# Causal cross-attention, then gated feed-forward with ternary weights and quantised tokens

A Trainium2 kernel in raw Bass, and a series of changes to it. Each change is traced through the code, then its result is given.

The kernel normalises 896 tokens in seven tiles, runs causal cross-attention over eight batch pairs, adds the result to the tokens, and applies a gated feed-forward with ternary weights and rounded token codes. PE writes most of its products, as numbered jobs, into the four PSUM banks `MI`, and scores and gate products into `SC`; ScalarE and VectorE copy the jobs out. `misc_written` counts finished jobs, and one `misc_read` semaphore per bank counts reads, so that `take_bank` reuses a bank only after its previous job was read and `wait_read` waits for a given job's copy. Pool builds the constants, normalises, widens keys and rounds, while the sync and ScalarE queues load the inputs. Work is issued slot by slot on each engine, and only semaphores order one engine against another.

## The inputs

The reference program's inputs, by name, type and shape:

~~~text
x: float32 [16, 56, 256]
ctx_512: float32 [16, 1500, 64]
L0_xattn_Wq: float32 [256, 256]
L0_xattn_Wkv_expand: float32 [512, 64]
L0_xattn_Wout: float32 [256, 256]
L0_ffn_w_gate: float32 [1024, 256]
L0_ffn_w_up: float32 [1024, 256]
L0_ffn_w_down: float32 [256, 1024]
~~~

## The kernel

This version passes the check below. Parts that the changes do not touch are left out, as marked.

~~~python
from contextlib import ExitStack
from concourse import mybir
F32, BF16, F16 = mybir.dt.float32, mybir.dt.bfloat16, mybir.dt.float16
ALU = mybir.AluOpType
ACT = mybir.ActivationFunctionType
AX_X = mybir.AxisListType.X
P = 128
EPS = 1e-5
NEG = -3.0e38
MAGIC = 1.5 * 2.0 ** 23
CODED = MAGIC + 0x4600
NT_SLOT0 = 8
GU0 = NT_SLOT0
HT0 = GU0 + 2
DN0 = HT0 + 1
OP_SLOTS = [3, 4, 5, 6, 7, 8, 9]
AMAX_SLOTS = [4, 5, 6, 7, 8, 10, 11]
XQ_SLOTS = [5, 6, 7, 8, 10, 12, 13]
LN1_SLOTS = {-1: [1, 2], 0: [3], 1: [4], 2: [5], 3: [6]}
ABS_SLOTS = {(1, 'vector'): [0], (2, 'scalar'): [1], (3, 'scalar'): [2]}
MEAN_SLOTS = [2, 3, 4]
ROUND_SLOTS = [3, 3, 4, 4, 5, 5]
SIGN_SLOTS = [4, 4, 5, 5, 6, 6]
WARM_PRODUCTS = 9
WARM_MORE = {('wkvT', 1): 3, ('ctxT', 0): 1}
X_PARTS = [(0, 1), (1, 3), (3, 7)]
SYNC_LOADS = ['x0', 'ctx0', 'ctx1', 'x1', 'x2', 'f0', 'wo0', 'f1', 'f2']
ACT_LOADS = ['wkv0', 'ctx2', 'ctx3', 'wq0', 'tables']
K_FIRST, K_REST, K_ALL = (0, 1), (1, 4), (0, 4)
MISC_JOBS = {-1: [('wkvT', 0), ('wkvT', 1), ('ctxT', 0), ('wqT', 0), ('k', 0, K_FIRST, (0, 1)), ('xT', 0), ('q', 0, 1), ('ctxT', 1)],
             0: [('k', 0, K_REST, (0,)), ('k', 1, K_ALL, (0,)), ('k', 0, K_REST, (1,)), ('k', 1, K_ALL, (1,)),
                 ('xT', 1), ('q', 1, 2), ('v', 0), ('v', 2)],
             1: [('xT', 2), ('xT', 3), ('q', 2, 4)],
             2: [('v', 1), ('v', 3)],
             3: [('woT', 0), ('xT', 4), ('xT', 5), ('q', 4, 6)],
             4: [('xT', 6)],
             5: [('q', 6, 8)]}
VECTOR_READS = [('wkvT', 1), ('ctxT', 0), ('k', 0, K_FIRST, (0, 1)), ('k', 0, K_REST, (1,))]
SUB_BEHIND = {0: 2, 1: 2}
KEY_GROUPS = [[(1, 2), (2, 4)], [(0, 2), (2, 4)]]
WIDENINGS = {0: [(0, 0, 0), (0, 1, 0), (0, 0, 1), (0, 1, 1)],
             2: [(1, 0, 0), (1, 1, 0)],
             3: [(1, 0, 1), (1, 1, 1)]}
ROUNDER = [('gpsimd', 'gpsimd'), ('gpsimd', 'gpsimd'), ('gpsimd', 'gpsimd'), ('gpsimd', 'gpsimd'), ('gpsimd', 'gpsimd'),
           ('gpsimd', 'gpsimd'), ('vector', 'gpsimd')]
FINISHER = ['gpsimd', 'gpsimd', 'gpsimd', 'gpsimd', 'gpsimd', 'vector', 'vector']
def xattn_ffn(nc, x, ctx_512, wq, wkv, wout, w_gate, w_up, w_down, out):
    B, S, C = x.shape
    L = ctx_512.shape[2]
    I = w_gate.shape[0]
    HD = 16
    R = 3
    NB = 4
    NH = C // HD
    T = B * S
    NT = T // P
    HALVES = C // P
    NP = B // 2
    PJ = NP // 2
    Q = 64
    RH = Q // HD
    HV = HD + 1
    CT = 2 * 2 * S
    KT = PJ * 2 * S
    VB = 4
    NC8 = I // P
    GC = 512
    NG = I // GC
    HC = GC // P
    WN = I * C
    WF = WN // P
    PIECE = 1024
    NPIECE = WF // PIECE
    SCALE = float(HD) ** -0.5
    assert T % P == 0 and S <= Q and HALVES == 2 and NG == 2 and KT <= 512 and NT == 7 and L == Q and NP == GU0
    SLOTS = DN0 + NT
    OP_AT = {s: t for t, s in enumerate(OP_SLOTS)}
    AMAX_AT = {s: t for t, s in enumerate(AMAX_SLOTS)}
# ... lines 79 to 81 left out
    DV = 1
    assert [t for s in sorted(LN1_SLOTS) for t in LN1_SLOTS[s]] == list(range(DV, NT)) and max(LN1_SLOTS) <= OP_SLOTS[0]
    K_JOBS = [job for s in sorted(MISC_JOBS) for job in MISC_JOBS[s] if job[0] == "k"]
    Q_JOBS = [job for s in sorted(MISC_JOBS) for job in MISC_JOBS[s] if job[0] == "q"]
# ... lines 86 to 90 left out
    def ht_halves(t):
        return [("ht", t, 0), ("ht", t, 1)] if t == NT - 1 else [("ht", t, None)]
    misc_no = {job: n for n, job in enumerate(misc[-1])}
    for s in range(SLOTS):
# ... lines 95 to 101 left out
        for job in at_jobs + tr_jobs + misc[s] + op_jobs + pv_jobs + at_last + ht_jobs + dn_jobs:
            misc_no[job] = len(misc_no)
    def reader(job):
        return "vector" if job in VECTOR_READS else "scalar"
    with ExitStack() as ctx:
        def sb(name, shape, dt=F32):
            return ctx.enter_context(nc.sbuf_tensor(name, shape, dt))
        def sem(name):
            return ctx.enter_context(nc.semaphore(name))
# ... lines 111 to 166 left out
        SC = ctx.enter_context(nc.psum_tensor("sc", [P, 4, 512], F32))
        MI = [ctx.enter_context(nc.psum_tensor(f"bank{i}", [P, 512], F32)) for i in range(NB)]
# ... lines 169 to 201 left out
        def rounded(t, c):
            e = ROUNDER[t][c]
            return hint_ready[e, c], sum(ROUNDER[i][c] == e for i in range(t + 1))
        def wait_read(eng, *jobs):
            for bank in range(NB):
                counts = [misc_no[j] // NB + 1 for j in jobs if misc_no[j] % NB == bank]
                if counts:
                    eng.wait_ge(misc_read[bank], max(counts))
        def misc_read_at(job):
            return misc_read[misc_no[job] % NB], misc_no[job] // NB + 1
        def finished(t):
            if FINISHER[t] == "vector":
                return misc_read_at(("dn", t))
            return o_ready, FINISHER[:t + 1].count("gpsimd")
        CONSTS = ["ident", "minus_half", "head_mask", "sel", "causal", "ident_h"]
        def const(eng, name):
            eng.wait_ge(const_ready, CONSTS.index(name) + 1)
        def x_part(t):
            return next(i for i, (a, b) in enumerate(X_PARTS) if a <= t < b)
        def widen(eng, ops, c, hf, g):
            j0, j1 = KEY_GROUPS[c][g]
            cols = slice(2 * S * j0, 2 * S * j1)
            n = 2 * S * (j1 - j0)
            const(eng, "head_mask")
            wait_read(eng, *[job for job in K_JOBS if job[1] == c and job[2][0] <= j0 < job[2][1] and hf in job[3]])
            ops.tensor_tensor(k_wide[:, c, hf, :, cols], kT[:, c, hf, None, cols].to_broadcast([P, RH, n]),
                              head_mask[:, 0:RH, None].to_broadcast([P, RH, n]),
                              ALU.mult).then_inc(kw_ready[c][g], 1)
        x_v = x.rearrange("b s c -> (b s) c").rearrange("(t p) c -> p t c", p=P)
        out_v = out.rearrange("b s c -> (b s) c").rearrange("(t p) c -> p t c", p=P)
        def round_h(eng, ops, engine, t, c):
            if ROUNDER[t][c] != engine:
                return
            eng.wait_ge(r_ready, t + 1)
            if t >= 2:
                eng.wait_ge(misc_written, misc_no[("ht", t - 2, None)] + 1)
            ops.tensor_scalar(h_int[:, t % 2, c, :], h_sb[:, t % 3, GC * c:GC * c + GC], r_tok[:, 1, t:t + 1], CODED,
                              ALU.mult, ALU.add).then_inc(hint_ready[engine, c], 1)
        block = ctx.enter_context(nc.Block())
        def load(eng, name):
            kind, i = (name[:-1], int(name[-1])) if name[-1].isdigit() else (name, 0)
            if kind == "x":
                a, b = X_PARTS[i]
                eng.dma_start(x_sb[:, a:b, :], x_v[:, a:b, :]).then_inc(x_in[i], 16)
            elif kind == "ctx":
                eng.dma_start(ctx_sb[S // 2 * i:S // 2 * i + S // 2, :, :],
                              ctx_512[i::4, 0:S, :].rearrange("b (k e) l -> k b (e l)", e=2)).then_inc(ctx_in, 16)
            elif kind == "wkv":
                eng.dma_start(wkv_sb[:, :, :], wkv.rearrange("(p o) c -> p o c", o=4)).then_inc(wkv_in, 16)
            elif kind == "wq":
                eng.dma_start(wq_sb[:, :, :], wq.rearrange("(o p) c -> p o c", p=P)).then_inc(wq_in, 16)
            elif kind == "wo":
                eng.dma_start(wo_sb[:, :, :], wout.rearrange("(o p) c -> p o c", p=P)).then_inc(wo_in, 16)
            else:
                w = (w_gate, w_up, w_down)[i]
                eng.dma_start(wf_sb[:, i, :].rearrange("p (a c) -> p a c", c=w.shape[1]),
                              w.rearrange("(a p) c -> p a c", p=P)).then_inc(wf_in[i], 16)
        def read_misc(eng, copy, job):
            n = misc_no[job]
            kind, i = job[0], job[1]
            bank = MI[n % NB]
            eng.wait_ge(misc_written, n + 1)
            if kind == "wkvT":
                last = copy(wkvT[:, :].rearrange("l (p o) -> l o p", o=4)[:, 2 * i:2 * i + 2, :],
                            bank[:, 0:2 * P].rearrange("l (o p) -> l o p", o=2))
            elif kind == "ctxT":
                last = copy(ctxT[:, KT // 2 * i:KT // 2 * i + KT // 2].rearrange("l (k e) -> l e k", e=2),
                            bank[:, 0:KT // 2].rearrange("l (e k) -> l e k", e=2))
            elif kind == "k" and job[2] == K_FIRST:
                const(eng, "head_mask")
                for hf in job[3]:
                    last = nc.vector.tensor_tensor(k_wide[:, i, hf, :, 0:2 * S],
                                                   bank[:, None, 2 * S * hf:2 * S * hf + 2 * S].to_broadcast([P, RH, 2 * S]),
                                                   head_mask[:, 0:RH, None].to_broadcast([P, RH, 2 * S]), ALU.mult)
            elif kind == "k":
                (j0, j1), hfs = job[2:]
                width = 2 * S * (j1 - j0)
                last = copy(kT[:, i, hfs[0]:hfs[-1] + 1, 2 * S * j0:2 * S * j1],
                            bank[:, 0:len(hfs) * width].rearrange("p (i k) -> p i k", i=len(hfs)))
            elif kind in ("wqT", "woT"):
                last = copy((wqT if kind == "wqT" else woT)[:, :, :],
                            bank[:, :].rearrange("p (i o) -> p i o", i=HALVES))
            elif kind == "xT":
                last = copy(xnT[:, :, P * i:P * i + P], bank[:, 0:C].rearrange("p (i o) -> p i o", i=HALVES))
            elif kind == "q":
                p0, p1 = job[1:]
                last = copy(qT[:, :, 2 * p0:2 * p1, 0:S],
                            bank[:, 0:2 * CT * (p1 - p0) // 2].rearrange("p (i b q) -> p i b q", i=HALVES, q=S), scale=SCALE)
            elif kind == "v":
                eng.wait_ge(pads_ready, 1)
                for par in range(2):
                    last = copy(v_wide[:, VB * i:VB * i + VB, :, HV * par:HV * par + HD],
                                bank[:, :].rearrange("p (b h d) -> p b h d", b=VB, d=HD),
                                scale=parity_mask[:, par:par + 1])
            elif kind == "mean":
                last = copy(w_scale[:, i:i + 1], bank[:, 0:1], bias=EPS)
            elif kind == "tr":
                if i >= 2:
                    eng.wait_ge(misc_written, misc_no[("pv", i - 2)] + 1)
                n0 = 4 * 2 * S * job[2]
                last = nc.scalar.activation(pT[:, i % 2, n0:n0 + 4 * 2 * S].rearrange("p (m b q) -> p m b q", m=4, b=2),
# ... lines 303 to 309 left out
            elif kind == "ht":
                if i >= 2:
                    eng.wait_ge(misc_written, misc_no[("dn", i - 2)] + 1)
                c0, c1 = (0, NC8) if job[2] is None else (HC * job[2], HC * job[2] + HC)
                codes = bank[:, :].bitcast(F16)[:, 0:P * (c1 - c0)]
# ... lines 315 to 330 left out
        def _(pool):
            def done(ins):
                ins.then_inc(const_ready, 1)
            def diagonal(ap, base, cols):
                return nc.gpsimd.affine_select(out=ap, in_=ap, compare_op=ALU.not_equal, fill=1.0, base=base,
                                               pattern=[[-1, cols]], channel_multiplier=1)
            own = sem("pool_chain")
            n = [0]
            def link(ins):
                n[0] += 1
                ins.then_inc(own, 1)
                pool.wait_ge(own, n[0])
            link(nc.gpsimd.memset(ident[:, :], 0.0))
            done(diagonal(ident[:, :], 0, P))
            done(nc.gpsimd.memset(minus_half[:, :], -0.5))
            link(nc.gpsimd.memset(head_mask[:, :], 1.0))
            link(nc.gpsimd.affine_select(out=head_mask[:, :], in_=head_mask[:, :], compare_op=ALU.is_ge, fill=0.0,
                                         base=0, pattern=[[-HD, 2 * RH]], channel_multiplier=1))
            link(nc.gpsimd.affine_select(out=head_mask[:, :], in_=head_mask[:, :], compare_op=ALU.is_ge, fill=0.0,
                                         base=HD - 1, pattern=[[HD, 2 * RH]], channel_multiplier=-1))
            done(nc.gpsimd.tensor_tensor(head_mask[:, 0:RH], head_mask[:, 0:RH], head_mask[:, RH:2 * RH], ALU.add))
            link(nc.gpsimd.memset(sel[:, :], 0.0))
            link(diagonal(sel[:, :], 0, Q))
            done(diagonal(sel[:, :], -Q, Q))
            link(nc.gpsimd.memset(causal[:, :], 0.0))
            link(nc.gpsimd.affine_select(out=causal[0:Q, :], in_=causal[0:Q, :], compare_op=ALU.is_ge, fill=NEG,
                                         base=0, pattern=[[-1, S]], channel_multiplier=1))
            done(nc.gpsimd.affine_select(out=causal[Q:, :], in_=causal[Q:, :], compare_op=ALU.is_ge, fill=NEG,
                                         base=0, pattern=[[-1, S]], channel_multiplier=1))
            const(pool, "causal")
            link(nc.gpsimd.memset(ident_h[:, :], 0.0))
            done(diagonal(ident_h[:, :], 0, P))
            def moments_to_factors(i):
                pool.wait_ge(mv_ready, i + 1)
                nc.gpsimd.tensor_scalar(veps[:, i:i + 1], mv[:, i:i + 1, 1], 1.0, EPS,
                                        ALU.mult, ALU.add).then_inc(veps_ready, 1)
                nc.gpsimd.tensor_scalar(negm[:, i:i + 1], mv[:, i:i + 1, 0], -1.0, 1.0,
                                        ALU.mult, ALU.mult).then_inc(negm_ready, 1)
            def power(i):
                pool.wait_ge(veps_ready, i + 1 - DV)
                nc.gpsimd.tensor_tensor(rstd[:, i:i + 1], veps[:, i:i + 1], minus_half[:, 0:1],
                                        ALU.pow).then_inc(rstd_ready, 1)
            def normalise(i, t, dst, ready):
                pool.wait_ge(negm_ready, i + 1 - DV)
                pool.wait_ge(rstd_ready, i + 1 - DV)
                nc.gpsimd.tensor_scalar(dst, x_sb[:, t, :], negm[:, i:i + 1], rstd[:, i:i + 1],
                                        ALU.add, ALU.mult).then_inc(ready, 1)
            def first_layer_norm(s):
                for t in LN1_SLOTS.get(s, []):
                    moments_to_factors(t)
                    power(t)
                    if t >= 4:
                        pool.wait_ge(misc_written, misc_no[("xT", t - 4)] + 1)
                    normalise(t, t, xn_sb[:, t % 4, :], xn_ready)
            for t in range(DV):
                pool.wait_ge(veps_first, t + 1)
                nc.gpsimd.tensor_tensor(rstd[:, t:t + 1], veps[:, t:t + 1], minus_half[:, 0:1],
                                        ALU.pow).then_inc(rstd_first, 1)
            first_layer_norm(-1)
            def widen_k(s):
                for c, hf, g in WIDENINGS.get(s, []):
                    widen(pool, nc.gpsimd, c, hf, g)
            def second_variance(s):
                if s in OP_AT:
                    moments_to_factors(NT + OP_AT[s])
            def second_rstd(s):
                if s in OP_AT:
                    power(NT + OP_AT[s])
            def second_layer_norm(s):
                if s in OP_AT:
                    t = OP_AT[s]
                    if t >= 2:
                        pool.wait_ge(y_amax_ready, t - 1)
                        pool.wait_ge(yint_ready, t - 1)
                    normalise(NT + t, t, y_sb[:, t % 2, :], yn_ready)
            def round_tokens(s):
                if s in AMAX_AT:
                    t = AMAX_AT[s]
                    pool.wait_ge(y_ready, t + 1)
                    if t >= 2:
                        pool.wait_ge(misc_written, misc_no[("xqT", t - 2)] + 1)
                    nc.gpsimd.tensor_scalar(y_int[:, t % 2, :], y_sb[:, t % 2, :], r_tok[:, 0, t:t + 1], CODED,
                                            ALU.mult, ALU.add).then_inc(yint_ready, 1)
            def round_weights(s):
                for i in range(3 * NPIECE):
                    if s == ROUND_SLOTS[i]:
                        w, c = divmod(i, NPIECE)
                        pool.wait_ge(w_inv_ready, w + 1)
                        piece = wf_sb[:, w, PIECE * c:PIECE * c + PIECE]
                        nc.gpsimd.tensor_scalar(piece, piece, w_inv[:, w:w + 1], MAGIC, ALU.mult,
                                                ALU.add).then_inc(w_int_ready, 1)
            def round_gated(s, c):
                t = s - GU0
                if 0 <= t < NT:
                    round_h(pool, nc.gpsimd, "gpsimd", t, c)
            def add_residual(s):
                t = s - DN0
                if 0 <= t < NT and FINISHER[t] != "vector":
                    wait_read(pool, ("dn", t))
                    nc.gpsimd.tensor_tensor(o_sb[:, t, :], o_sb[:, t, :], x_sb[:, t, :],
                                            ALU.add).then_inc(o_ready, 1)
# ... lines 432 to 448 left out
        def _(act):
            def load_tables(function):
                nc.scalar.activation(table_out[:, :], table_in[:, :], function)
            for name in ACT_LOADS:
# ... lines 453 to 455 left out
                else:
                    load(act, name)
            def copy(dst, src, scale=1.0, bias=0.0):
                return nc.scalar.activation(dst, src, ACT.Copy, scale=scale, bias=bias)
            for job in misc[-1]:
                if reader(job) == "scalar":
                    read_misc(act, copy, job)
            def read_misc_banks(s, first, last):
                jobs = [job for job in misc[s] if reader(job) == "scalar"]
                for job in jobs[first:last]:
                    read_misc(act, copy, job)
            def read_attention(u):
                if 0 <= u < NP:
                    read_misc(act, copy, ("aT", u))
            def exponentials(s):
                u = s - 1
                if 0 <= u < NP:
                    read_misc(act, copy, ("tr", u, 0))
                    read_misc(act, copy, ("tr", u, 1))
                if u == NP - 1:
                    load_tables(ACT.Silu)
            def sum_magnitudes(s):
                for w in ABS_SLOTS.get((s, "scalar"), []):
                    act.wait_ge(wf_in[w], 16)
                    nc.scalar.activation(tern[:, w, :], wf_sb[:, w, :], ACT.Abs,
                                         accum_out=asum[:, w:w + 1]).then_inc(asum_ready[w], 1)
            def ternary_signs(s):
                for i in range(3 * NPIECE):
                    if s == SIGN_SLOTS[i]:
                        act.wait_ge(w_int_ready, i + 1)
                        w, c = divmod(i, NPIECE)
                        cols = slice(PIECE * c, PIECE * c + PIECE)
                        nc.scalar.activation(tern[:, w, cols], wf_sb[:, w, cols], ACT.Sign,
                                             bias=minus_magic[:, :]).then_inc(tern_ready, 1)
            def silu_gate(s, c):
                t = s - GU0
                if 0 <= t < NT:
                    act.wait_ge(gu_scale_ready, t + 1)
                    j = 4 * t + 2 * c
                    act.wait_ge(gu_written, j + 1)
                    if t >= 2:
                        act.wait_ge(h_ready, NG * (t - 2) + c + 1)
                    nc.scalar.activation(g_sb[:, t % 2, GC * c:GC * c + GC], SC[:, j % 4, :], ACT.Silu,
                                         scale=s_out[:, 0, t:t + 1]).then_inc(silu_ready, 1)
            def read_gated(s):
                if 0 <= s - HT0 < NT:
                    read_misc(act, copy, ht_halves(s - HT0)[0])
            def scale_down_product(s):
                t = s - DN0
                if 0 <= t < NT and FINISHER[t] != "vector":
                    n = misc_no[("dn", t)]
                    act.wait_ge(misc_written, n + 1)
                    act.wait_ge(dn_scale_ready, t + 1)
                    nc.scalar.activation(o_sb[:, t, :], MI[n % NB][:, 0:C], ACT.Copy,
                                         scale=s_out[:, 2, t:t + 1]).then_inc(misc_read[n % NB], 1)
            for s in range(NT_SLOT0):
                read_attention(s - 2)
# ... lines 513 to 528 left out
        def _(dve):
            def copy(dst, src, scale=None, bias=None):
                if bias is not None:
                    return nc.vector.tensor_scalar(dst, src, 1.0 if scale is None else scale, bias, ALU.mult, ALU.add)
                if scale is not None:
                    return nc.vector.tensor_scalar(dst, src, scale, 1.0, ALU.mult, ALU.mult)
                return nc.vector.tensor_copy(dst, src)
# ... lines 536 to 547 left out
            def ln1_moments(first, last):
                for t in range(first, last):
                    dve.wait_ge(x_in[x_part(t)], 16)
                    nc.vector.bn_stats(stats[:, t, :], x_sb[:, t, :]).then_inc(stats_ready, 1)
                for t in range(first, last):
                    dve.wait_ge(stats_ready, t + 1)
                    nc.vector.bn_aggr(mv[:, t, :], stats[:, t, :]).then_inc(mv_ready, 1)
            def scores_of(u):
                b = 2 * (u % 2)
                return SC[:, b:b + 2, 0:2 * CT].rearrange("p r (h k) -> p r h k", k=S)
            for t in range(DV):
                ln1_moments(t, t + 1)
                dve.wait_ge(mv_ready, t + 1)
                nc.vector.tensor_scalar(veps[:, t:t + 1], mv[:, t, 1:2], 1.0, EPS,
                                        ALU.mult, ALU.add).then_inc(veps_first, 1)
            for t in range(DV):
                dve.wait_ge(rstd_first, t + 1)
                nc.vector.tensor_scalar(xn_sb[:, t, :], x_sb[:, t, :], mv[:, t, 0:1], rstd[:, t:t + 1],
                                        ALU.subtract, ALU.mult).then_inc(xn_first, 1)
            for job in misc[-1]:
                if reader(job) == "vector":
# ... lines 569 to 572 left out
            def read_misc_banks(s, first, last):
                jobs = [job for job in misc[s] if reader(job) == "vector"]
                for job in jobs[first:last]:
                    read_misc(dve, copy, job)
            def sum_magnitudes(s):
                for w in ABS_SLOTS.get((s, "vector"), []):
                    dve.wait_ge(wf_in[w], 16)
                    nc.vector.tensor_reduce(asum[:, w:w + 1], wf_sb[:, w, :], axis=AX_X, op=ALU.add,
                                            apply_absolute_value=True).then_inc(asum_ready[w], 1)
            def score_maxima(s):
                u = s
                if u < NP:
                    dve.wait_ge(scores_written, u + 1)
                    nc.vector.tensor_reduce(mx[:, u % R, :].rearrange("p (r h) -> p r h", r=2), scores_of(u), axis=AX_X,
                                            op=ALU.max).then_inc(max_ready, 1)
# ... lines 588 to 598 left out
            def divide_by_sums(u):
                if 0 <= u < NP:
                    n = misc_no[("pv", u)]
                    sums = MI[n % NB][:, 0:NH * HV].rearrange("p (h d) -> p h d", h=NH)
                    dve.wait_ge(misc_written, n + 1)
                    nc.vector.reciprocal(rden[:, u % 2, :, None], sums[:, :, HD:HV]).then_inc(rden_ready, 1)
                    dve.wait_ge(rden_ready, u + 1)
                    if u >= 2:
                        dve.wait_ge(misc_written, misc_no[("aT", u - 2)] + 1)
                    nc.vector.tensor_tensor(attn[:, u % 2, :].rearrange("p (h d) -> p h d", h=NH), sums[:, :, 0:HD],
                                            rden[:, u % 2, :, None].to_broadcast([P, NH, HD]),
                                            ALU.mult).then_inc(misc_read[n % NB], 1)
            def first_moments(s):
                for t in LN1_SLOTS.get(s, []):
                    ln1_moments(t, t + 1)
            def add_attention(s):
                if s in OP_AT:
                    t = OP_AT[s]
                    n = misc_no[("op", t)]
                    dve.wait_ge(misc_written, n + 1)
                    nc.vector.tensor_tensor(x_sb[:, t, :], MI[n % NB][:, 0:C], x_sb[:, t, :],
                                            ALU.add).then_inc(misc_read[n % NB], 1)
            def second_stats(s):
                if s in OP_AT:
                    t = OP_AT[s]
                    wait_read(dve, ("op", t))
                    nc.vector.bn_stats(stats[:, NT + t, :], x_sb[:, t, :]).then_inc(stats_ready, 1)
            def second_moments(s):
                if s in OP_AT:
                    t = OP_AT[s]
                    dve.wait_ge(stats_ready, NT + t + 1)
                    nc.vector.bn_aggr(mv[:, NT + t, :], stats[:, NT + t, :]).then_inc(mv_ready, 1)
            def token_maxima(s):
                if s in AMAX_AT:
                    t = AMAX_AT[s]
                    dve.wait_ge(yn_ready, t + 1)
                    nc.vector.tensor_reduce(amax[:, 0, t:t + 1], y_sb[:, t % 2, :], axis=AX_X, op=ALU.max,
                                            apply_absolute_value=True).then_inc(y_amax_ready, 1)
            def token_scales(s):
                if s in AMAX_AT:
                    t = AMAX_AT[s]
                    dve.wait_ge(y_amax_ready, t + 1)
                    nc.vector.tensor_scalar(s_tok[:, 0, t:t + 1], amax[:, 0, t:t + 1], 1.0 / 127.0, EPS,
                                            ALU.mult, ALU.add).then_inc(y_scale_ready, 1)
            def invert_token_scales(s):
                if s in AMAX_AT:
                    t = AMAX_AT[s]
                    dve.wait_ge(y_scale_ready, t + 1)
                    nc.vector.reciprocal(r_tok[:, 0, t:t + 1], s_tok[:, 0, t:t + 1]).then_inc(y_ready, 1)
            def gate_up_scales(s):
                if s in AMAX_AT:
                    t = AMAX_AT[s]
                    dve.wait_ge(y_scale_ready, t + 1)
                    wait_read(dve, ("mean", 0), ("mean", 1))
                    nc.vector.tensor_tensor(s_out[:, 0:2, t], w_scale[:, 0:2], s_tok[:, 0, t:t + 1].to_broadcast([P, 2]),
                                            ALU.mult).then_inc(gu_scale_ready, 1)
            def invert_weight_scale(s):
                for w in range(3):
                    if s == MEAN_SLOTS[w]:
                        wait_read(dve, ("mean", w))
                        nc.vector.reciprocal(w_inv[:, w:w + 1], w_scale[:, w:w + 1]).then_inc(w_inv_ready, 1)
            def gate_times_up(s, c):
                t = s - GU0
                if 0 <= t < NT:
                    j = 4 * t + 2 * c + 1
                    cols = slice(GC * c, GC * c + GC)
                    dve.wait_ge(gu_written, j + 1)
                    dve.wait_ge(silu_ready, NG * t + c + 1)
                    if t >= 3:
                        dve.wait_ge(*rounded(t - 3, c))
                    nc.vector.scalar_tensor_tensor(h_sb[:, t % 3, cols], SC[:, j % 4, :], s_out[:, 1, t:t + 1],
                                                   g_sb[:, t % 2, cols], ALU.mult, ALU.mult).then_inc(h_ready, 1)
            def gated_maxima(s):
                t = s - GU0
                if 0 <= t < NT:
                    dve.wait_ge(h_ready, NG * (t + 1))
                    nc.vector.tensor_reduce(amax[:, 1, t:t + 1], h_sb[:, t % 3, :], axis=AX_X, op=ALU.max,
                                            apply_absolute_value=True).then_inc(h_amax_ready, 1)
            def gated_scales(s):
                t = s - GU0
                if 0 <= t < NT:
                    dve.wait_ge(h_amax_ready, t + 1)
                    nc.vector.tensor_scalar(s_tok[:, 1, t:t + 1], amax[:, 1, t:t + 1], 1.0 / 127.0, EPS,
                                            ALU.mult, ALU.add).then_inc(h_scale_ready, 1)
            def invert_gated_scales(s):
                t = s - GU0
                if 0 <= t < NT:
                    dve.wait_ge(h_scale_ready, t + 1)
                    nc.vector.reciprocal(r_tok[:, 1, t:t + 1], s_tok[:, 1, t:t + 1]).then_inc(r_ready, 1)
                    wait_read(dve, ("mean", 2))
                    nc.vector.tensor_tensor(s_out[:, 2, t:t + 1], s_tok[:, 1, t:t + 1], w_scale[:, 2:3],
                                            ALU.mult).then_inc(dn_scale_ready, 1)
            def round_gated(s, c):
                t = s - GU0
                if 0 <= t < NT:
                    round_h(dve, nc.vector, "vector", t, c)
            def read_last_gated(s):
                if s - HT0 == NT - 1:
                    read_misc(dve, copy, ("ht", NT - 1, 1))
            def add_down_product(s):
                t = s - DN0
                if 0 <= t < NT:
                    if FINISHER[t] != "vector":
                        return
                    n = misc_no[("dn", t)]
                    dve.wait_ge(misc_written, n + 1)
                    dve.wait_ge(dn_scale_ready, t + 1)
                    nc.vector.scalar_tensor_tensor(o_sb[:, t, :], MI[n % NB][:, 0:C], s_out[:, 2, t:t + 1],
                                                   x_sb[:, t, :], ALU.mult, ALU.add).then_inc(misc_read[n % NB], 1)
            for s in range(NT_SLOT0):
                divide_by_sums(s - 2)
# ... lines 710 to 746 left out
        def _(pe):
            def mm(*a, **k):
                return nc.tensor.matmul(*a, **k)
            def take_bank(job):
                n = misc_no[job]
                if n >= NB:
                    pe.wait_ge(misc_read[n % NB], n // NB)
                return MI[n % NB]
            def write_values(i):
                jobs = [("v", i), ("v", i + 2)]
                assert misc_no[jobs[1]] == misc_no[jobs[0]] + 1
                wait_read(pe, ("wkvT", 0), ("wkvT", 1), ("ctxT", 0), ("ctxT", 1))
                pe.wait_ge(pads_ready, 1)
                both = [take_bank(job) for job in jobs]
                wv = wkvT[:, C:2 * C].rearrange("l (h e d) -> l e h d", e=2, d=HD)
                for b in range(VB):
                    c0 = S * (VB * i + b)
                    for half in range(2):
                        rows = slice(Q * half, Q * half + Q)
                        for par in range(2):
                            last = mm(both[half][Q * par:Q * par + Q, P * b:P * b + P], ctxT[rows, c0:c0 + Q],
                                      wv[rows, par, :, :], start=True, stop=True)
                            if b == VB - 1 and par == 1:
                                last.then_inc(misc_written, 1)
            def write_misc(job):
                kind, i = job[0], job[1]
                if kind == "v":
                    if i < 2:
                        write_values(i)
                    return
                bank = take_bank(job)
                if kind == "wkvT":
                    const(pe, "ident")
                    pe.wait_ge(wkv_in, 16)
                    for o in range(2):
                        for c in range(2):
                            last = mm(bank[Q * c:Q * c + Q, P * o:P * o + P], wkv_sb[:, 2 * i + o, :], ident[:, :],
                                      start=True, stop=True)
                elif kind == "ctxT":
                    pe.wait_ge(ctx_in, 64)
                    for e in range(2):
                        for c in range(2):
                            last = mm(bank[Q * c:Q * c + Q, 2 * S * e:2 * S * e + 2 * S],
                                      ctx_sb[:, 2 * c + i, L * e:L * e + L], ident[0:2 * S, 0:2 * S], start=True, stop=True)
                elif kind == "k":
                    rows = slice(Q * i, Q * i + Q)
                    (j0, j1), hfs = job[2:]
                    n = 2 * S * (j1 - j0)
                    wait_read(pe, ("wkvT", 0), ("wkvT", 1), ("ctxT", 0), *[("ctxT", 1)] * (j1 > 2))
                    for k, hf in enumerate(hfs):
                        last = mm(bank[:, n * k:n * k + n], wkvT[rows, P * hf:P * hf + P],
                                  ctxT[rows, 2 * S * j0:2 * S * j1], start=True, stop=True)
                elif kind in ("wqT", "woT"):
                    pe.wait_ge(wq_in if kind == "wqT" else wo_in, 16)
                    w = wq_sb if kind == "wqT" else wo_sb
                    for a in range(HALVES):
                        for o in range(HALVES):
                            last = nc.tensor.transpose(bank[:, C * a + P * o:C * a + P * o + P],
                                                       w[:, o, P * a:P * a + P], ident[:, :])
                elif kind == "xT":
                    if i < DV:
                        pe.wait_ge(xn_first, i + 1)
                    else:
                        pe.wait_ge(xn_ready, i + 1 - DV)
                    for a in range(HALVES):
                        last = nc.tensor.transpose(bank[:, P * a:P * a + P], xn_sb[:, i % 4, P * a:P * a + P],
                                                   ident[:, :])
                elif kind == "q":
                    p0, p1 = job[1:]
                    n = 2 * S * (p1 - p0)
                    t = (2 * S * p1 - 1) // P
                    wait_read(pe, ("wqT", 0), *[("xT", n) for n in range(t + 1)])
                    for o in range(HALVES):
                        for a in range(HALVES):
                            last = mm(bank[:, n * o:n * o + n], wqT[:, a, P * o:P * o + P],
                                      xnT[:, a, 2 * S * p0:2 * S * p1], start=(a == 0), stop=(a == HALVES - 1))
                elif kind == "mean":
                    pe.wait_ge(pads_ready, 2)
                    pe.wait_ge(asum_ready[i], 1)
                    last = mm(bank[:, 0:1], mean_w[:, :], asum[:, i:i + 1], start=True, stop=True)
                elif kind == "xqT":
                    pe.wait_ge(yint_ready, i + 1)
                    const(pe, "ident_h")
                    codes = y_int[:, i % 2, :].bitcast(F16)
                    for a in range(HALVES):
                        last = nc.tensor.transpose(bank[:, :].bitcast(F16)[:, P * a:P * a + P],
                                                   codes[:, 2 * P * a:2 * P * a + 2 * P:2], ident_h[:, :])
                last.then_inc(misc_written, 1)
            def scores(s):
                u = s
                if u >= NP:
                    return
                c, j = divmod(u, PJ)
                b = 2 * (u % 2)
                if u >= 2:
                    pe.wait_ge(sub_ready, u - 1)
                if u == 0:
                    const(pe, "causal")
                    pe.wait_ge(pads_ready, 1)
                wait_read(pe, *[job for job in Q_JOBS if job[1] == u])
                if u == 0:
                    wait_read(pe, ("k", 0, K_FIRST, (0, 1)))
                for g, (j0, _) in enumerate(KEY_GROUPS[c]):
                    if j0 == j:
                        pe.wait_ge(kw_ready[c][g], HALVES)
                for r in range(2):
                    rows = slice(Q * r, Q * r + Q)
                    for par in range(2):
                        out_ = SC[Q * par:Q * par + Q, b + r, 0:2 * CT].rearrange("p (h k) -> p h k", k=S)
                        mm(out_, sel[rows, :], causal[rows, None, :].to_broadcast([Q, 2 * RH, S]), start=True, stop=False)
                for hf in range(HALVES):
                    for r in range(2):
                        rows = slice(Q * r, Q * r + Q)
                        for par in range(2):
                            c0 = S * (2 * j + par)
                            out_ = SC[Q * par:Q * par + Q, b + r, CT * hf:CT * hf + CT]
                            last = mm(out_.rearrange("p (h k) -> p h k", k=S), qT[rows, hf, 2 * u + par, :],
                                      k_wide[rows, c, hf, :, c0:c0 + S], start=False, stop=(hf == HALVES - 1))
                last.then_inc(scores_written, 1)
            def transpose_scores(s):
                u = s - 1
                if 0 <= u < NP:
                    pe.wait_ge(sub_ready, u + 1)
                    for r in range(2):
                        bank = take_bank(("tr", u, r))
                        for m in range(4):
                            h0 = 2 * RH * r + 2 * m
                            last = nc.tensor.transpose(bank[:, P * m:P * m + P],
                                                       shifted[:, u % R, h0:h0 + 2, :].rearrange("p h k -> p (h k)"),
# ... lines 876 to 890 left out
            def transpose_attention(u):
                if 0 <= u < NP:
                    bank = take_bank(("aT", u))
                    wait_read(pe, ("pv", u))
                    for a in range(HALVES):
                        last = nc.tensor.transpose(bank[:, P * a:P * a + P], attn[:, u % 2, P * a:P * a + P], ident[:, :])
                    last.then_inc(misc_written, 1)
# ... lines 898 to 914 left out
            def warm_up(n):
                for _ in range(n):
                    mm(SC[:, 3, :], warm[:, 0:P], warm[:, :], start=True, stop=True)
# ... lines 918 to 922 left out
            def misc_products(s):
                for job in misc[s]:
                    write_misc(job)
            def output_projection(s):
                if s in OP_AT:
                    t = OP_AT[s]
                    need = (P * (t + 1) - 1) // (2 * S)
                    bank = take_bank(("op", t))
                    wait_read(pe, ("woT", 0), *[("aT", u) for u in range(need + 1)])
                    for a in range(HALVES):
                        last = mm(bank[:, 0:C], attnT[:, a, P * t:P * t + P], woT[:, a, :],
                                  start=(a == 0), stop=(a == HALVES - 1))
                    last.then_inc(misc_written, 1)
# ... lines 936 to 982 left out
_INS = ["x", "ctx_512", "L0_xattn_Wq", "L0_xattn_Wkv_expand", "L0_xattn_Wout",
        "L0_ffn_w_gate", "L0_ffn_w_up", "L0_ffn_w_down"]
_OUTS = [((16, 56, 256), "float32")]
def kernel(**inputs):
# ... lines 987 to 992 left out
    for name in _INS:
        a = _np.ascontiguousarray(inputs[name])
        arrays[f"in_{name}_dram"] = a
        args.append(nc.dram_tensor(f"in_{name}_dram", a.shape, _mybir.dt.from_np(a.dtype), kind="ExternalInput").ap())
    for i, (shape, dtype) in enumerate(_OUTS):
        dt = _mybir.dt.from_np(_np.dtype(dtype))
        args.append(nc.dram_tensor(f"out_{i}_dram", shape, dt, kind="ExternalOutput").ap())
# ... lines 1000 to 1003 left out
~~~

## The check

Each version is built for the chip and then run in the instruction-level simulator with its race detector on. The run must end, and the outputs must be finite and agree with the reference within bounds. A version can fail by a data race (a PSUM bank conflict among them), a semaphore race, a deadlock, NaN or inf, wrong values, a read of memory that it has not written, or a refusal by the build. The simulator fills memory that was never written with NaN and refuses most reads of bytes that still belong to an earlier tile.

## Change 1, to the kernel above

This one passes the check and is taken as given; some later changes start from it.

~~~diff
--- before.py
+++ after.py
@@ -35,11 +35,11 @@
              3: [('woT', 0), ('xT', 4), ('xT', 5), ('q', 4, 6)],
              4: [('xT', 6)],
              5: [('q', 6, 8)]}
-VECTOR_READS = [('wkvT', 1), ('ctxT', 0), ('k', 0, K_FIRST, (0, 1)), ('k', 0, K_REST, (1,))]
+VECTOR_READS = [('wkvT', 1), ('ctxT', 0), ('k', 0, K_FIRST, (0, 1)), ('k', 0, K_REST, (1,)), ('k', 1, K_ALL, (1,))]
 SUB_BEHIND = {0: 2, 1: 2}
-KEY_GROUPS = [[(1, 2), (2, 4)], [(0, 2), (2, 4)]]
-WIDENINGS = {0: [(0, 0, 0), (0, 1, 0), (0, 0, 1), (0, 1, 1)],
-             2: [(1, 0, 0), (1, 1, 0)],
+WIDE = [('k', 0, K_FIRST, (0, 1)), ('k', 0, K_REST, (0,)), ('k', 0, K_REST, (1,))]
+KEY_GROUPS = [[], [(0, 2), (2, 4)]]
+WIDENINGS = {2: [(1, 0, 0), (1, 1, 0)],
              3: [(1, 0, 1), (1, 1, 1)]}
 ROUNDER = [('gpsimd', 'gpsimd'), ('gpsimd', 'gpsimd'), ('gpsimd', 'gpsimd'), ('gpsimd', 'gpsimd'), ('gpsimd', 'gpsimd'),
            ('gpsimd', 'gpsimd'), ('vector', 'gpsimd')]
@@ -267,12 +267,20 @@
             elif kind == "ctxT":
                 last = copy(ctxT[:, KT // 2 * i:KT // 2 * i + KT // 2].rearrange("l (k e) -> l e k", e=2),
                             bank[:, 0:KT // 2].rearrange("l (e k) -> l e k", e=2))
-            elif kind == "k" and job[2] == K_FIRST:
+            elif kind == "k" and job in WIDE and reader(job) == "scalar":
                 const(eng, "head_mask")
+                (j0, j1), (hf,) = job[2:]
+                for h in range(RH):
+                    last = nc.scalar.activation(k_wide[:, i, hf, h, 2 * S * j0:2 * S * j1], bank[:, 0:2 * S * (j1 - j0)],
+                                                ACT.Copy, scale=head_mask[:, h:h + 1])
+            elif kind == "k" and job in WIDE:
+                const(eng, "head_mask")
+                (j0, j1), hfs = job[2:]
+                width = 2 * S * (j1 - j0)
                 for hf in job[3]:
-                    last = nc.vector.tensor_tensor(k_wide[:, i, hf, :, 0:2 * S],
-                                                   bank[:, None, 2 * S * hf:2 * S * hf + 2 * S].to_broadcast([P, RH, 2 * S]),
-                                                   head_mask[:, 0:RH, None].to_broadcast([P, RH, 2 * S]), ALU.mult)
+                    last = nc.vector.tensor_tensor(k_wide[:, i, hf, :, 2 * S * j0:2 * S * j1],
+                                                   bank[:, None, width * (hf - hfs[0]):width * (hf - hfs[0]) + width].to_broadcast([P, RH, width]),
+                                                   head_mask[:, 0:RH, None].to_broadcast([P, RH, width]), ALU.mult)
             elif kind == "k":
                 (j0, j1), hfs = job[2:]
                 width = 2 * S * (j1 - j0)
@@ -844,11 +852,10 @@
                     const(pe, "causal")
                     pe.wait_ge(pads_ready, 1)
                 wait_read(pe, *[job for job in Q_JOBS if job[1] == u])
-                if u == 0:
-                    wait_read(pe, ("k", 0, K_FIRST, (0, 1)))
+                wait_read(pe, *[job for job in WIDE if job[1] == c and job[2][0] <= j < job[2][1]])
                 for g, (j0, _) in enumerate(KEY_GROUPS[c]):
                     if j0 == j:
-                        pe.wait_ge(kw_ready[c][g], HALVES)
+                        pe.wait_ge(kw_ready[c][g], sum(cg == (c, g) for ws in WIDENINGS.values() for cg in [(w[0], w[2]) for w in ws]))
                 for r in range(2):
                     rows = slice(Q * r, Q * r + Q)
                     for par in range(2):
~~~

## Change 2, to the kernel above

~~~diff
--- before.py
+++ after.py
@@ -21,10 +21,10 @@
 MEAN_SLOTS = [2, 3, 4]
 ROUND_SLOTS = [3, 3, 4, 4, 5, 5]
 SIGN_SLOTS = [4, 4, 5, 5, 6, 6]
-WARM_PRODUCTS = 9
+WARM_PRODUCTS = 6
 WARM_MORE = {('wkvT', 1): 3, ('ctxT', 0): 1}
 X_PARTS = [(0, 1), (1, 3), (3, 7)]
-SYNC_LOADS = ['x0', 'ctx0', 'ctx1', 'x1', 'x2', 'f0', 'wo0', 'f1', 'f2']
+SYNC_LOADS = ['x0', 'ctx0', 'ctx1', 'hold', 'x1', 'x2', 'f0', 'wo0', 'f1', 'f2']
 ACT_LOADS = ['wkv0', 'ctx2', 'ctx3', 'wq0', 'tables']
 K_FIRST, K_REST, K_ALL = (0, 1), (1, 4), (0, 4)
 MISC_JOBS = {-1: [('wkvT', 0), ('wkvT', 1), ('ctxT', 0), ('wqT', 0), ('k', 0, K_FIRST, (0, 1)), ('xT', 0), ('q', 0, 1), ('ctxT', 1)],
~~~

The change lowers `WARM_PRODUCTS` from 9 to 6 and inserts a `'hold'` entry into `SYNC_LOADS` after `'ctx1'`. Two things are to be checked: whether `load` takes the name `'hold'` to a branch that issues no transfer, and whether a count of 16 on `wf_in[0]` means that every write to `wf_sb[:, 0, :]` has landed.

`load` splits the name first. `'hold'` does not end in a digit, so `kind, i` is `("hold", 0)`. None of the tests for `"x"`, `"ctx"`, `"wkv"`, `"wq"` and `"wo"` matches, and the `else` branch takes `w = (w_gate, w_up, w_down)[i]` with `i` 0. The entry therefore starts a full transfer of `w_gate` into `wf_sb[:, 0, :]` and adds 16 to `wf_in[0]`.

`'f0'`, three entries later, issues the same transfer to the same bytes, and `load` has no wait between the two. The Trainium skill's page "DMA: Bandwidth & Descriptors" says that a later DMA may finish its write before an earlier one, on the same queue too. Two unordered writes meet in `wf_sb`.

Taken alone, the pair stores equal bytes. `wf_in[0]` now ends at 32, so `dve.wait_ge(wf_in[w], 16)` can pass while `'f0'` still writes.

Verdict: it fails with a data race.

Result: the version failed with a data race.

~~~text
RaceCondition: Single-core race (core 0)
WRITE(wf_sb) without proper synchronization with prior op WRITE(wf_sb) that updates wf_in0 to 16, but this WRITE only waited on wf_in0 >= 0. Both are SDMA packets (numbered per (queue, engine) ring, over the whole run, in the order their producers registered them): prior is packets on HWDGE queue of SP (qSPDynamicHW) engines 0,1,2,3,4,5,6,7,8,9,10,11,12,13,14,15 (#3 on engine 0); current is packets on HWDGE queue of SP (qSPDynamicHW) engines 0,1,2,3,4,5,6,7,8,9,10,11,12,13,14,15 (#6 on engine 0): same ring (engine 0), but no packet from #3 up to (not including) #6 carries DMB or WB, and a bit  [cut]
[cut]
~~~

## Change 3, on top of change 1

~~~diff
--- before.py
+++ after.py
@@ -27,15 +27,8 @@
 SYNC_LOADS = ['x0', 'ctx0', 'ctx1', 'x1', 'x2', 'f0', 'wo0', 'f1', 'f2']
 ACT_LOADS = ['wkv0', 'ctx2', 'ctx3', 'wq0', 'tables']
 K_FIRST, K_REST, K_ALL = (0, 1), (1, 4), (0, 4)
-MISC_JOBS = {-1: [('wkvT', 0), ('wkvT', 1), ('ctxT', 0), ('wqT', 0), ('k', 0, K_FIRST, (0, 1)), ('xT', 0), ('q', 0, 1), ('ctxT', 1)],
-             0: [('k', 0, K_REST, (0,)), ('k', 1, K_ALL, (0,)), ('k', 0, K_REST, (1,)), ('k', 1, K_ALL, (1,)),
-                 ('xT', 1), ('q', 1, 2), ('v', 0), ('v', 2)],
-             1: [('xT', 2), ('xT', 3), ('q', 2, 4)],
-             2: [('v', 1), ('v', 3)],
-             3: [('woT', 0), ('xT', 4), ('xT', 5), ('q', 4, 6)],
-             4: [('xT', 6)],
-             5: [('q', 6, 8)]}
-VECTOR_READS = [('wkvT', 1), ('ctxT', 0), ('k', 0, K_FIRST, (0, 1)), ('k', 0, K_REST, (1,)), ('k', 1, K_ALL, (1,))]
+MISC_JOBS = {-1: [("wkvT", 0), ("wkvT", 1), ("ctxT", 0), ("wqT", 0), ("k", 0, K_FIRST, (0, 1)), ("xT", 0), ("q", 0, 1), ("ctxT", 1)], 0: [("k", 0, K_REST, (0,)), ("k", 1, K_ALL, (0,)), ("k", 0, K_REST, (1,)), ("k", 1, K_ALL, (1,)), ("xT", 1), ("q", 1, 2), ("v", 0), ("v", 2)], 1: [("xT", 2), ("xT", 3), ("q", 2, 4)], 2: [("v", 1), ("v", 3)], 3: [("woT", 0), ("xT", 4), ("xT", 5), ("q", 4, 6)], 4: [("xT", 6)], 5: [("q", 6, 8)]}
+VECTOR_READS = [('wkvT', 1), ('ctxT', 0), ('k', 0, K_FIRST, (0, 1)),('k', 0, K_REST, (1,))]
 SUB_BEHIND = {0: 2, 1: 2}
 WIDE = [('k', 0, K_FIRST, (0, 1)), ('k', 0, K_REST, (0,)), ('k', 0, K_REST, (1,))]
 KEY_GROUPS = [[], [(0, 2), (2, 4)]]
@@ -276,11 +269,11 @@
             elif kind == "k" and job in WIDE:
                 const(eng, "head_mask")
                 (j0, j1), hfs = job[2:]
-                width = 2 * S * (j1 - j0)
+                n = 2 * S * (j1 - j0)
                 for hf in job[3]:
                     last = nc.vector.tensor_tensor(k_wide[:, i, hf, :, 2 * S * j0:2 * S * j1],
-                                                   bank[:, None, width * (hf - hfs[0]):width * (hf - hfs[0]) + width].to_broadcast([P, RH, width]),
-                                                   head_mask[:, 0:RH, None].to_broadcast([P, RH, width]), ALU.mult)
+                                                   bank[:, None, n * (hf - hfs[0]):n * (hf - hfs[0]) + n].to_broadcast([P, RH, n]),
+                                                   head_mask[:, 0:RH, None].to_broadcast([P, RH, n]), ALU.mult)
             elif kind == "k":
                 (j0, j1), hfs = job[2:]
                 width = 2 * S * (j1 - j0)
~~~

The change reformats the job tables, returns `('k', 1, K_ALL, (1,))` to ScalarE, and renames `width` to `n` in the VectorE `WIDE` branch of `read_misc`. Two things are to be checked: whether each `WIDE` read raises the `misc_read` semaphore of the bank it read, and whether ScalarE's `read_misc_banks` calls reach the returned job before `widen` needs its part of `kT`.

In `read_misc` the job's number is `n = misc_no[job]`; it selects `bank = MI[n % NB]`, and wherever a bank's raise is printed it reads `misc_read[n % NB]`. The VectorE `WIDE` branch now assigns `n = 2 * S * (j1 - j0)`. ScalarE's `WIDE` branch does not, so job 8 keeps bank 0. On VectorE, job 4 gets 112 and still maps to bank 0. Job 10, `('k', 0, K_REST, (1,))`, gets 336, and 336 % 4 is 0 where its bank is 2.

So `misc_read[0]` receives raises for jobs 0, 4, 8 and, wrongly, 10. `take_bank` for job 12, `("xT", 1)`, waits for 3. VectorE's read of job 10 and ScalarE's read of job 8 are unordered, so the third raise can be either, and PE may write bank 0 while job 8 is being read. Bank 2's missing raise would stop job 14, which PE reaches after job 12.

With four entries in `VECTOR_READS`, ScalarE's slot 0 list has the same seven jobs as in the kernel at the top. Job 11 brings `misc_read[3]` to 3, as `widen` asks in slots 2 and 3. That place holds.

Verdict: it fails with a semaphore race.

Result: the version failed with a semaphore race.

~~~text
SemaphoreRace: PE (I-1053) waits for semaphore $132 misc_read0 >= 3, which can be met by Activation (I-351) (incremented it to 3) and also by DVE (I-623) (incremented it to 4): on hardware the wait may pass after either.
~~~

## Change 4, to the kernel above

~~~diff
--- before.py
+++ after.py
@@ -778,9 +778,9 @@
                 if kind == "wkvT":
                     const(pe, "ident")
                     pe.wait_ge(wkv_in, 16)
-                    for o in range(2):
+                    for o in range(4):
                         for c in range(2):
-                            last = mm(bank[Q * c:Q * c + Q, P * o:P * o + P], wkv_sb[:, 2 * i + o, :], ident[:, :],
+                            last = mm(bank[Q * c:Q * c + Q, o:C:4], wkv_sb[:, o, :], ident[:, Q * i:Q * i + Q],
                                       start=True, stop=True)
                 elif kind == "ctxT":
                     pe.wait_ge(ctx_in, 64)
~~~

The `wkvT` products in `write_misc` now loop over four values of `o`, use a 64-column slice of `ident`, and write every fourth column of the bank. Two things are to be checked: whether the strided outputs together fill all the bank columns that are read, and whether the column order in the bank matches the rearrangement by which `read_misc` copies it into `wkvT`.

`read_misc` takes `bank[:, 0:2 * P]`, 256 columns. For each `o` from 0 to 3 the slice `o:C:4` names 64 columns, and `ident[:, Q * i:Q * i + Q]` supplies 64. The four sets interleave without overlap, 4 × 64 = 256, and `c` covers both groups of 64 partitions. Every column that is read is filled.

`wkv` is loaded by `"(p o) c -> p o c", o=4`, so `wkv_sb[p, o]` is row 4p + o. The identity slice selects p from 64i to 64i + 63, so bank column x holds row 256i + x. The copy still uses `"l (o p) -> l o p"` and carries bank column 128o + p to `wkvT` column 4p + 2i + o. For `i == 0`, row 1 lands in column 4 and row 128 in column 1.

Job 0 now holds rows 0 to 255 only, yet for p of 64 and above its columns land at 256 or higher, where `wv = wkvT[:, C:2 * C]` takes the value weights. Keys and values come from misplaced weight rows, and the output is wrong.

Verdict: it gives wrong values.

Result: the version gave wrong values.

~~~text
output 0 (16, 56, 256): relative error 6.247e-02 (under 2e-2 is asked for); farthest at (11, 53, 88): -1.223336100578308 for -0.8889783620834351
~~~

## Change 5, on top of change 1

~~~diff
--- before.py
+++ after.py
@@ -28,8 +28,8 @@
 ACT_LOADS = ['wkv0', 'ctx2', 'ctx3', 'wq0', 'tables']
 K_FIRST, K_REST, K_ALL = (0, 1), (1, 4), (0, 4)
 MISC_JOBS = {-1: [('wkvT', 0), ('wkvT', 1), ('ctxT', 0), ('wqT', 0), ('k', 0, K_FIRST, (0, 1)), ('xT', 0), ('q', 0, 1), ('ctxT', 1)],
-             0: [('k', 0, K_REST, (0,)), ('k', 1, K_ALL, (0,)), ('k', 0, K_REST, (1,)), ('k', 1, K_ALL, (1,)),
-                 ('xT', 1), ('q', 1, 2), ('v', 0), ('v', 2)],
+             0: [('xT', 1), ('k', 0, K_REST, (0,)), ('k', 1, K_ALL, (0,)), ('k', 0, K_REST, (1,)), ('k', 1, K_ALL, (1,)),
+                 ('q', 1, 2), ('v', 0), ('v', 2)],
              1: [('xT', 2), ('xT', 3), ('q', 2, 4)],
              2: [('v', 1), ('v', 3)],
              3: [('woT', 0), ('xT', 4), ('xT', 5), ('q', 4, 6)],
@@ -852,10 +852,11 @@
                     const(pe, "causal")
                     pe.wait_ge(pads_ready, 1)
                 wait_read(pe, *[job for job in Q_JOBS if job[1] == u])
-                wait_read(pe, *[job for job in WIDE if job[1] == c and job[2][0] <= j < job[2][1]])
+                if u == 0:
+                    wait_read(pe, ("k", 0, K_FIRST, (0, 1)))
                 for g, (j0, _) in enumerate(KEY_GROUPS[c]):
                     if j0 == j:
-                        pe.wait_ge(kw_ready[c][g], sum(cg == (c, g) for ws in WIDENINGS.values() for cg in [(w[0], w[2]) for w in ws]))
+                        pe.wait_ge(kw_ready[c][g], HALVES)
                 for r in range(2):
                     rows = slice(Q * r, Q * r + Q)
                     for par in range(2):
~~~

The change puts `('xT', 1)` first in slot 0 and replaces the `WIDE` wait in `scores` with a wait on the first key job at `u == 0`. Two things are to be checked: whether `scores` for later pairs is ordered after the `K_REST` writes to `k_wide`, and whether `xn_ready` can reach `('xT', 1)`'s count without work queued behind that job.

Slot 0 now numbers `('xT', 1)` 8, the `K_REST` jobs 9 and 11, the `K_ALL` jobs 10 and 12, `('q', 1, 2)` 13 and the `v` jobs 14 and 15. `scores` at `u == 1` waits for the read of job 13, so that product was issued before. Job 13's `take_bank` had waited for `misc_read[1]` at 3, the read of job 9. The same loop in `misc_products` goes on to `write_values(0)`, whose bank for job 15 needs `misc_read[3]` at 3, the read of job 11. PE has thus waited for both `K_REST` writes before pair 1; pairs 2 and 3 follow. At `u == 0` job 4 is named, and `HALVES` is 2, the number of Pool writes in each later group.

`('xT', 1)` asks for `xn_ready` at 1. `LN1_SLOTS` lists tile 1 under -1, ahead of slot 0, and for that tile Pool's `first_layer_norm(-1)` waits on other engines only for its moments, since `if t >= 4:` skips the `misc_written` wait. VectorE's reads in `misc[-1]` are jobs 1, 2 and 4, and bank 0 needs jobs 0 and 4. All are numbered below 8.

Verdict: it passes the check.

Result: the version passed the check.

## Change 6, on top of change 1

~~~diff
--- before.py
+++ after.py
@@ -27,15 +27,8 @@
 SYNC_LOADS = ['x0', 'ctx0', 'ctx1', 'x1', 'x2', 'f0', 'wo0', 'f1', 'f2']
 ACT_LOADS = ['wkv0', 'ctx2', 'ctx3', 'wq0', 'tables']
 K_FIRST, K_REST, K_ALL = (0, 1), (1, 4), (0, 4)
-MISC_JOBS = {-1: [('wkvT', 0), ('wkvT', 1), ('ctxT', 0), ('wqT', 0), ('k', 0, K_FIRST, (0, 1)), ('xT', 0), ('q', 0, 1), ('ctxT', 1)],
-             0: [('k', 0, K_REST, (0,)), ('k', 1, K_ALL, (0,)), ('k', 0, K_REST, (1,)), ('k', 1, K_ALL, (1,)),
-                 ('xT', 1), ('q', 1, 2), ('v', 0), ('v', 2)],
-             1: [('xT', 2), ('xT', 3), ('q', 2, 4)],
-             2: [('v', 1), ('v', 3)],
-             3: [('woT', 0), ('xT', 4), ('xT', 5), ('q', 4, 6)],
-             4: [('xT', 6)],
-             5: [('q', 6, 8)]}
-VECTOR_READS = [('wkvT', 1), ('ctxT', 0), ('k', 0, K_FIRST, (0, 1)), ('k', 0, K_REST, (1,)), ('k', 1, K_ALL, (1,))]
+MISC_JOBS = {-1: [("wkvT", 0), ("wkvT", 1), ("ctxT", 0), ("wqT", 0), ("k", 0, K_FIRST, (0, 1)), ("xT", 0), ("q", 0, 1), ("ctxT", 1)], 0: [("xT", 1), ("k", 0, K_REST, (0,)), ("k", 1, K_ALL, (0,)), ("k", 0, K_REST, (1,)), ("k", 1, K_ALL, (1,)), ("q", 1, 2), ("v", 0), ("v", 2)], 1: [("xT", 2), ("xT", 3), ("q", 2, 4)], 2: [("v", 1), ("v", 3)], 3: [("woT", 0), ("xT", 4), ("xT", 5), ("q", 4, 6)], 4: [("xT", 6)], 5: [("q", 6, 8)]}
+VECTOR_READS = [('wkvT', 1), ('ctxT', 0), ('k', 0, K_FIRST, (0, 1)),('k', 0, K_REST, (1,))]
 SUB_BEHIND = {0: 2, 1: 2}
 WIDE = [('k', 0, K_FIRST, (0, 1)), ('k', 0, K_REST, (0,)), ('k', 0, K_REST, (1,))]
 KEY_GROUPS = [[], [(0, 2), (2, 4)]]
@@ -276,11 +269,11 @@
             elif kind == "k" and job in WIDE:
                 const(eng, "head_mask")
                 (j0, j1), hfs = job[2:]
-                width = 2 * S * (j1 - j0)
+                n = 2 * S * (j1 - j0)
                 for hf in job[3]:
                     last = nc.vector.tensor_tensor(k_wide[:, i, hf, :, 2 * S * j0:2 * S * j1],
-                                                   bank[:, None, width * (hf - hfs[0]):width * (hf - hfs[0]) + width].to_broadcast([P, RH, width]),
-                                                   head_mask[:, 0:RH, None].to_broadcast([P, RH, width]), ALU.mult)
+                                                   bank[:, None, n * (hf - hfs[0]):n * (hf - hfs[0]) + n].to_broadcast([P, RH, n]),
+                                                   head_mask[:, 0:RH, None].to_broadcast([P, RH, n]), ALU.mult)
             elif kind == "k":
                 (j0, j1), hfs = job[2:]
                 width = 2 * S * (j1 - j0)
~~~

The change moves `('xT', 1)` to the front of slot 0, returns `('k', 1, K_ALL, (1,))` to ScalarE, and renames `width` to `n` in the VectorE `WIDE` branch of `read_misc`. Two things are to be checked: whether `xn_ready` can serve `('xT', 1)` ahead of the key jobs, and whether each `WIDE` read raises its own bank's `misc_read` semaphore.

`("xT", 1)` becomes job 8 and waits for `xn_ready` at `i + 1 - DV`, which is 1. Tile 1 is listed under -1 in `LN1_SLOTS`, and Pool's `first_layer_norm(-1)` normalises it without any `misc_written` wait, which only `t >= 4` has. That order can be served.

The `K_REST` reads are now jobs 9, on ScalarE, and 11, on VectorE. `read_misc` numbers a job by `n = misc_no[job]`, and printed raises use `misc_read[n % NB]`. The VectorE branch overwrites `n` with `2 * S * (j1 - j0)`: 112 for job 4, still bank 0, but 336 for job 11, remainder 0, where job 11 lies in bank 3.

`("k", 1, K_ALL, (1,))`, job 12, takes bank 0 when `misc_read[0]` is at 3, meant as jobs 0, 4 and 8. Job 11's product is issued before, so VectorE's stray raise can be the third while ScalarE still reads job 8; no wait orders them. PE then writes bank 0 under that read. `misc_read[3]` stays one short for job 15, a wait that PE meets after job 12's.

Verdict: it fails with a semaphore race.

Result: the version failed with a semaphore race.

~~~text
SemaphoreRace: DVE (I-623) increments semaphore 132:misc_read0 from 3 to 4 and is not ordered after PE (I-1053)'s wait for it >= 3, which can be met by Activation (I-347) (incremented it to 3) and also by this update: on hardware the wait may pass after either.
~~~

## Change 7, on top of change 1

~~~diff
--- before.py
+++ after.py
@@ -21,10 +21,10 @@
 MEAN_SLOTS = [2, 3, 4]
 ROUND_SLOTS = [3, 3, 4, 4, 5, 5]
 SIGN_SLOTS = [4, 4, 5, 5, 6, 6]
-WARM_PRODUCTS = 9
+WARM_PRODUCTS = 6
 WARM_MORE = {('wkvT', 1): 3, ('ctxT', 0): 1}
 X_PARTS = [(0, 1), (1, 3), (3, 7)]
-SYNC_LOADS = ['x0', 'ctx0', 'ctx1', 'x1', 'x2', 'f0', 'wo0', 'f1', 'f2']
+SYNC_LOADS = ['x0', 'ctx0', 'ctx1', 'hold', 'x1', 'x2', 'f0', 'wo0', 'f1', 'f2']
 ACT_LOADS = ['wkv0', 'ctx2', 'ctx3', 'wq0', 'tables']
 K_FIRST, K_REST, K_ALL = (0, 1), (1, 4), (0, 4)
 MISC_JOBS = {-1: [('wkvT', 0), ('wkvT', 1), ('ctxT', 0), ('wqT', 0), ('k', 0, K_FIRST, (0, 1)), ('xT', 0), ('q', 0, 1), ('ctxT', 1)],
@@ -240,6 +240,9 @@
         block = ctx.enter_context(nc.Block())
         def load(eng, name):
             kind, i = (name[:-1], int(name[-1])) if name[-1].isdigit() else (name, 0)
+            if kind == "hold":
+                eng.wait_ge(wkv_in, 16)
+                return
             if kind == "x":
                 a, b = X_PARTS[i]
                 eng.dma_start(x_sb[:, a:b, :], x_v[:, a:b, :]).then_inc(x_in[i], 16)
@@ -262,8 +265,7 @@
             bank = MI[n % NB]
             eng.wait_ge(misc_written, n + 1)
             if kind == "wkvT":
-                last = copy(wkvT[:, :].rearrange("l (p o) -> l o p", o=4)[:, 2 * i:2 * i + 2, :],
-                            bank[:, 0:2 * P].rearrange("l (o p) -> l o p", o=2))
+                last = copy(wkvT[:, C * i:C * i + C], bank[:, 0:C])
             elif kind == "ctxT":
                 last = copy(ctxT[:, KT // 2 * i:KT // 2 * i + KT // 2].rearrange("l (k e) -> l e k", e=2),
                             bank[:, 0:KT // 2].rearrange("l (e k) -> l e k", e=2))
@@ -366,8 +368,6 @@
             done(nc.gpsimd.affine_select(out=causal[Q:, :], in_=causal[Q:, :], compare_op=ALU.is_ge, fill=NEG,
                                          base=0, pattern=[[-1, S]], channel_multiplier=1))
             const(pool, "causal")
-            link(nc.gpsimd.memset(ident_h[:, :], 0.0))
-            done(diagonal(ident_h[:, :], 0, P))
             def moments_to_factors(i):
                 pool.wait_ge(mv_ready, i + 1)
                 nc.gpsimd.tensor_scalar(veps[:, i:i + 1], mv[:, i:i + 1, 1], 1.0, EPS,
@@ -394,6 +394,8 @@
                 pool.wait_ge(veps_first, t + 1)
                 nc.gpsimd.tensor_tensor(rstd[:, t:t + 1], veps[:, t:t + 1], minus_half[:, 0:1],
                                         ALU.pow).then_inc(rstd_first, 1)
+            link(nc.gpsimd.memset(ident_h[:, :], 0.0))
+            done(diagonal(ident_h[:, :], 0, P))
             first_layer_norm(-1)
             def widen_k(s):
                 for c, hf, g in WIDENINGS.get(s, []):
@@ -786,9 +788,9 @@
                 if kind == "wkvT":
                     const(pe, "ident")
                     pe.wait_ge(wkv_in, 16)
-                    for o in range(2):
+                    for o in range(4):
                         for c in range(2):
-                            last = mm(bank[Q * c:Q * c + Q, P * o:P * o + P], wkv_sb[:, 2 * i + o, :], ident[:, :],
+                            last = mm(bank[Q * c:Q * c + Q, o:C:4], wkv_sb[:, o, :], ident[:, Q * i:Q * i + Q],
                                       start=True, stop=True)
                 elif kind == "ctxT":
                     pe.wait_ge(ctx_in, 64)
@@ -800,7 +802,7 @@
                     rows = slice(Q * i, Q * i + Q)
                     (j0, j1), hfs = job[2:]
                     n = 2 * S * (j1 - j0)
-                    wait_read(pe, ("wkvT", 0), ("wkvT", 1), ("ctxT", 0), *[("ctxT", 1)] * (j1 > 2))
+                    wait_read(pe, ("wkvT", 0), ("ctxT", 0), *[("ctxT", 1)] * (j1 > 2))
                     for k, hf in enumerate(hfs):
                         last = mm(bank[:, n * k:n * k + n], wkvT[rows, P * hf:P * hf + P],
                                   ctxT[rows, 2 * S * j0:2 * S * j1], start=True, stop=True)
~~~

The change makes each `wkvT` job produce 256 consecutive columns, drops the second job from the `k` wait, adds a `wkv_in` hold to the sync loads, shortens warm-up and builds `ident_h` later. Two things are to be checked: whether every `wkvT` column read by `k` products comes from `("wkvT", 0)`, and whether `const_ready` reaches `ident_h`'s count only once `ident_h` is complete.

`wkv_sb[p, o]` is row 4p + o of `wkv`. `ident[:, Q * i:Q * i + Q]` selects p from 64i to 64i + 63, and the output `o:C:4` puts that row in bank column 4(p - 64i) + o. Bank column x holds row 256i + x, all 256 columns are written, and `copy(wkvT[:, C * i:C * i + C], bank[:, 0:C])` keeps the order. The `k` products read `P * hf:P * hf + P` with `hf` 0 or 1, columns 0 to 255, which job 0 alone writes. `write_values` reads 256 to 511 and still waits for both jobs.

Five `done` calls precede `const(pool, "causal")`, which waits for 5. The sixth is on the diagonal of `ident_h`, and `link` makes Pool wait for the memset first. A count of 6 therefore means a finished `ident_h`. In between, Pool waits for `veps_first`, which of all the loads needs only `'x0'`, listed before `'hold'`.

`'hold'` waits for `wkv_in` at 16 and returns without a transfer. `'wkv0'`, first in `ACT_LOADS`, raises it. The dropped warm-up products carry no semaphore.

Verdict: it passes the check.

Result: the version passed the check.
